# A change to a kernel

A Trainium2 kernel in raw Bass. Each change is traced through the code before it is run; then its result is given, and at the end why.

## The inputs

From the reference program:

~~~python
kernel_name = 'mk_adj_resnorm_d2_adj_r2_0e04cb'
~~~

The reference program's inputs, by name, type and shape:

~~~text
x: float32 [64, 128, 256]
adj: int32 [64, 128, 128]
L0_gnn_Wq: float32 [256, 256]
L0_gnn_Wk: float32 [256, 256]
L0_gnn_Wv: float32 [256, 256]
L0_gnn_Wo: float32 [256, 256]
L1_gnn_attn_w: float32 [3, 512]
L1_gnn_attn_b: float32 [3]
L1_gnn_W1: float32 [3, 256, 1024]
L1_gnn_b1: float32 [3, 1024]
L1_gnn_W2: float32 [3, 1024, 256]
L1_gnn_b2: float32 [3, 256]
L1_gnn_g1: float32 [3, 256]
L1_gnn_beta1: float32 [3, 256]
L1_gnn_g2: float32 [3, 256]
L1_gnn_beta2: float32 [3, 256]
~~~

## The kernel

This version passes the check below. Parts that the changes do not touch are left out, as marked.

~~~python
from contextlib import ExitStack
import concourse.bass as bass
from concourse import mybir
F32 = mybir.dt.float32
F32R = mybir.dt.float32r
I32 = mybir.dt.int32
ALU = mybir.AluOpType
ACT = mybir.ActivationFunctionType
P = 128
GROUP = 4
EPS = 1e-5
MASKED = -1e30
FFB = [0, 1, 2, 0, 1, 2, 0, 1]
START = 1
# ... lines 15 to 21 left out
def gnn_kernel(nc, x_in, xT_in, adj, Wq, Wk, Wv, Wo, attn_w, attn_b, W1, b1c, W2, b2, g1, g1c, beta1, beta1c, g2, beta2, out):
    B, N, D = x_in.shape
    L, _, F = W1.shape
# ... lines 25 to 28 left out
    NG = B // GROUP
    TOK = GROUP * N
    T = L * NG
    SCALE = 1.0 / float(DK) ** 0.5
    assert N == P and KT == 2 and TOK == 512 and FT == 8 and NG % 2 == 0
    hist = nc.dram_tensor("hist", [T + NG, GROUP, N, D], F32).ap()
    mask_hist = nc.dram_tensor("mask_hist", [NG, GROUP, N, N], F32).ap()
    x_g = x_in.rearrange("(t j) p d -> t j p d", j=GROUP)
    adj_g = adj.rearrange("(t j) p m -> t j p m", j=GROUP)
    out_g = out.rearrange("(t j) p d -> t j p d", j=GROUP)
    def layer_of(t):
        l = t >> (NG.bit_length() - 1)
        return l if isinstance(l, int) else nc.s_assert_within(
            l, 0, L - 1, skip_runtime_bounds_check_because="t is a step, below L * NG")
    def block_of(dram, t):
        return dram[bass.ds(t, 1)].rearrange("o j p d -> p (o j) d")
    with ExitStack() as whole:
        def tensor_maker(ctx, stage=""):
            return lambda name, shape, dt=F32: ctx.enter_context(nc.sbuf_tensor(stage + name, shape, dt))
        def sem_maker(ctx):
            return lambda *names: [ctx.enter_context(nc.semaphore(n)) for n in names]
        sb, sems = tensor_maker(whole), sem_maker(whole)
        ps = whole.enter_context(nc.psum_tensor("ps", [P, 8, 512], F32))
        ident = sb("ident", [P, P])
        b1_cols = sb("b1_cols", [P, L, FT])
        g1_cols = sb("g1_cols", [P, L, KT])
        beta1_cols = sb("beta1_cols", [P, L, KT])
        affine = sb("affine", [P, L, 5, D])
        b2_rows = sb("b2_rows", [P, L, D])
        half_neg = sb("half_neg", [P, GROUP])
        eps = sb("eps", [P, GROUP])
# ... lines 60 to 62 left out
        mv = [sb(f"mv{i}", [P, GROUP, 2]) for i in range(2)]
        inv = sb("inv", [P, 4, GROUP])
        xo = [sb(f"xo{i}", [P, GROUP, D]) for i in range(2)]
# ... lines 66 to 70 left out
        g_ld = sems("g_ld_even", "g_ld_odd")
        m_ld = sems("m_ld_even", "m_ld_odd")
        mask1_st = sems("mask1_st_even", "mask1_st_odd")
        mv_out, ln_chain, ln_out = sems("mv_out", "ln_chain", "ln_out")
        ident_set, const_ld, w_ld, aff_set = sems("ident_set", "const_ld", "w_ld", "aff_set")
        stored = sems("stored_even", "stored_odd")
# ... lines 77 to 80 left out
        def load_step(e, t, par, half):
            e.wait_ge(stored[par], START + 16 * (half + 1))
            e.dma_start(gx[par][:, :, 0:D], block_of(hist, t)).then_inc(g_ld[par], 16)
# ... lines 84 to 87 left out
            e.dma_start(gmask[par][:], block_of(mask_hist, t & (NG - 1))).then_inc(m_ld[par], 16)
# ... lines 89 to 91 left out
        def hold_dve(e, sem, value):
            e.wait_ge(sem, value)
            n = holds["dve"] = holds["dve"] + 1
            e.memset(fence_dve[:, n:n + 1], 0.0)
        def hold_pool(e, sem, value):
            e.wait_ge(sem, value)
            n = holds["pool"] = holds["pool"] + 1
            e.tensor_tensor(fence_pool[:, n:n + 1], half_neg[:, 0:1], half_neg[:, 0:1], ALU.add)
        def layernorm_on_pool(e, chain, n0, stats, inv, y, dest, done=None):
            e.tensor_tensor(inv[:, 0, :], stats[:, :, 1], eps[:], ALU.add).then_inc(chain, 1)
            e.tensor_scalar(inv[:, 1, :], stats[:, :, 0], -1.0, None, ALU.mult).then_inc(chain, 1)
            e.wait_ge(chain, n0 + 1)
            e.tensor_tensor(inv[:, 2, :], inv[:, 0, :], half_neg[:], ALU.pow).then_inc(chain, 1)
            e.wait_ge(chain, n0 + 3)
            e.tensor_tensor(inv[:, 3, :], inv[:, 1, :], inv[:, 2, :], ALU.mult).then_inc(chain, 1)
            hold_pool(e, chain, n0 + 4)
            for j in range(GROUP):
                last = e.tensor_scalar(dest[:, j, :], y[:, j, 0:D], inv[:, 2, j:j + 1], inv[:, 3, j:j + 1],
                                       ALU.mult, ALU.add)
            last.then_inc(chain if done is None else done, 1)
        def ln_group(e, t, par):
            e.wait_ge(mv_out, t + 1)
            layernorm_on_pool(e, ln_chain, 4 * t, mv[par], inv, y[par], xo[par], ln_out)
            e.wait_ge(ln_out, START + t + 1)
        with ExitStack() as ctx:
# ... lines 117 to 140 left out
            wa_ld = sems("wqk_ld", "wvo_ld")
            wa_split, xT_ld = sems("wa_split", "xT_ld")
            x_ld = sems("x_ld_even", "x_ld_odd")
            (masks_made, xT_hi_out, xT_lo_out, proj_made, proj_out, s_made, scored, exped,
             pT_made, pT_out_b, pT_out_a, pv_made, den_inv, rden_out, rdenT_made, rdenT_out, att_out,
             attT_hi_out, attT_lo_out, wo_made, y_out, bn_out, eye_made, eye_added) = sems(
# ... lines 147 to 154 left out
            def steps(e, body, first=0):
                with e.Fori(first, NG // 2 - 1) as q:
                    for par in range(2):
                        body(q, par, True, True)
                body(NG // 2 - 1, 0, True, False)
                body(NG // 2 - 1, 1, False, False)
# ... lines 161 to 169 left out
            def _(e):
                def load(t, par):
                    e.dma_start(xl[par][:], block_of(x_g, t)).then_inc(x_ld[par], 16)
                    e.dma_start(adjl[par][:], block_of(adj_g, t)).then_inc(x_ld[par], 16)
# ... lines 174 to 176 left out
                for sem in stored + mask1_st:
                    e.sem_inc(sem, START)
                def on_all(c):
                    return c.rearrange("(o l) d -> o l d", o=1).to_broadcast([P, L, D])
                def load_constants():
                    for n, c in ((0, g1), (1, beta1), (3, g2), (4, beta2)):
                        e.dma_start(affine[:, :, n, :], on_all(c)).then_inc(const_ld, 16)
# ... lines 184 to 189 left out
                e.dma_start(adjl[0][:], block_of(adj_g, 0)).then_inc(x_ld[0], 16)
                e.dma_start(xl[0][:], block_of(x_g, 0)).then_inc(x_ld[0], 16)
# ... lines 192 to 199 left out
                def body(q, par, more, xT_more=True):
                    t = 2 * q + par
                    e.wait_ge(masks_made, 2 * (t + 1))
                    e.dma_start(block_of(mask_hist, t), mask1[par][:]).then_inc(mask1_st[par], 16)
# ... lines 204 to 206 left out
                    if more:
                        e.wait_ge(y_out, START + GROUP * (t + 1))
                        load(t + 2, par)
                    if not isinstance(t, int) or t < NG - 1:
                        e.wait_ge(ln_out, START + t + 1)
                        e.dma_start(block_of(hist, t), xo[par][:]).then_inc(stored[par], 16)
                with e.Fori(0, NG // 2 - 2) as q:
                    for par in range(2):
                        body(q, par, True)
                body(NG // 2 - 2, 0, True)
                body(NG // 2 - 2, 1, True, False)
                for t in range(2):
                    e.wait_ge(mask1_st[t], START + 16)
                    load_step(e, t, t, 0)
                body(NG // 2 - 1, 0, False, False)
                body(NG // 2 - 1, 1, False, False)
                for par in range(2):
                    e.wait_ge(mask1_st[par], START + 16 * (NG // 2))
            @block.gpsimd
            def _(e):
# ... lines 227 to 230 left out
                e.memset(eps[:], EPS)
                e.memset(half_neg[:], -0.5).then_inc(eye_made, 1)
                e.sem_inc(ln_out, START)
                e.wait_ge(eye_made, 2)
                e.wait_ge(ident_set, 1)
                def score_mask(q1, par):
                    hold_pool(e, x_ld[par], 32 * (q1 + 1))
                    for j in range(GROUP):
                        ins = e.tensor_scalar(mask[par][:, j, :], adjl[par][:, j, :], 0.0, -MASKED, ALU.is_equal, ALU.mult)
                    ins.then_inc(masks_made, 1)
                def link_mask(q1, par, t1):
                    for j in range(GROUP):
                        ins = e.tensor_scalar(adj_f[:, j, :], adjl[par][:, j, :], 1.0, None, ALU.mult)
                    ins.then_inc(eye_added, 1)
                    e.wait_ge(eye_added, 2 * t1 + 1)
                    for j in range(GROUP):
                        ins = e.tensor_tensor(eye_sum[:, j, :], adj_f[:, j, :], ident[:], ALU.add)
                    ins.then_inc(eye_added, 1)
                    hold_pool(e, eye_added, 2 * t1 + 2)
                    hold_pool(e, mask1_st[par], START + 16 * q1)
                    for j in range(GROUP):
                        ins = e.tensor_scalar(mask1[par][:, j, :], eye_sum[:, j, :], 0.0, MASKED, ALU.is_le, ALU.mult)
                    ins.then_inc(masks_made, 1)
                PARTS = [(k, slice(n * TOK // 2, (n + 1) * TOK // 2)) for k in range(KT) for n in range(2)]
                def split_xT(t1, par):
                    hold_pool(e, xT_ld, 16 * (t1 + 1))
                    if not isinstance(t1, int) or t1 >= 2:
# ... lines 258 to 263 left out
                    for k, half in PARTS:
                        ins = e.tensor_tensor(lo[:, k, half], xT_raw[:, k, half], hi[:, k, half].bitcast(F32), ALU.subtract)
# ... lines 266 to 270 left out
                def body(q, par, a1, a2):
# ... lines 272 to 280 left out
                    if isinstance(t, int) and t == NG - 1:
                        e.wait_ge(const_ld, 16 * 8)
                        e.tensor_tensor(affine[:, :, 2, :], affine[:, :, 1, :], b2_rows[:], ALU.add).then_inc(aff_set, 1)
                        return
                    e.wait_ge(stored[par], START + 16 * q)
# ... lines 286 to 288 left out
            def _(e):
                e.wait_ge(ident_set, 1)
                def project(t1, par, n, parts=(0, 1)):
# ... lines 292 to 295 left out
                    if 0 in parts and (n >= 2 or not isinstance(t1, int) or t1):
# ... lines 297 to 322 left out
                def output_product(i, has2):
                    if has2:
                        e.wait_ge(scored, i + 3)
                    e.wait_ge(y_out, START + i)
# ... lines 327 to 330 left out
                def body(q, par, a1, a2, before=True):
                    t = 2 * q + par
                    for j, i, has1, (has2, t2, par2, j2) in graphs(q, par, a1):
                        e.wait_ge(exped, 2 * i + 1)
                        e.wait_ge(rdenT_out, START + i)
# ... lines 336 to 340 left out
                        e.wait_ge(att_out, START + i)
# ... lines 342 to 359 left out
                        if has2:
                            e.wait_ge(scored, i + 2)
                            e.wait_ge(y_out, START + i)
# ... lines 363 to 379 left out
            def _(e):
                e.sem_inc(rdenT_out, START)
# ... lines 382 to 415 left out
            def _(e):
                e.sem_inc(y_out, START)
                e.sem_inc(att_out, START)
                def split_weights(n):
                    pair = slice(2 * n, 2 * n + 2)
                    e.wait_ge(wa_ld[n], 32)
                    if n == 0:
                        e.tensor_scalar(w_hi[:, 0], w_raw[:, 0], -SCALE, None, ALU.mult)
                        e.tensor_copy(w_hi[:, 1], w_raw[:, 1]).then_inc(wa_split, 1)
                        e.wait_ge(wa_split, 1)
                        e.scalar_tensor_tensor(out=w_lo[:, 0], in0=w_raw[:, 0], scalar=-SCALE, in1=w_hi[:, 0].bitcast(F32),
                                               op0=ALU.mult, op1=ALU.subtract)
                        e.tensor_tensor(w_lo[:, 1], w_raw[:, 1], w_hi[:, 1].bitcast(F32), ALU.subtract).then_inc(wa_split, 1)
# ... lines 429 to 431 left out
                    e.tensor_tensor(w_lo[:, pair], w_raw[:, pair], w_hi[:, pair].bitcast(F32), ALU.subtract).then_inc(wa_split, 1)
                def masked_scores(i, t_, par, j):
                    if j == 0:
                        e.wait_ge(masks_made, 2 * t_ + 1)
                    hold_dve(e, s_made, i + 1)
                    for h in range(NH):
                        r, c = h % 4, h // 4
                        ins = e.tensor_tensor_reduce(out=probs[j % 2][:, h, :], in0=S[:, r, c * N:(c + 1) * N],
                                                     in1=mask[par][:, j, :], scale=1.0, scalar=-LOWEST,
                                                     op0=ALU.add, op1=ALU.min, accum_out=neg_peak[j % 2][:, h:h + 1])
                    ins.then_inc(scored, 1)
                def statistics(i, par, j):
                    e.wait_ge(y_out, START + i + 1)
                    e.bn_stats(stats[:, j, :], y[par][:, j, :]).then_inc(bn_out, 1)
                    if j == GROUP - 1:
                        hold_dve(e, bn_out, i + 1)
                        for n in range(GROUP):
                            ins = e.bn_aggr(mv[par][:, n, :], stats[:, n, :])
                        ins.then_inc(mv_out, 1)
                def residual(q, i, par, j, before):
                    if j == 0:
                        if before:
                            e.wait_ge(ln_out, START + 2 * q + par - 1)
                        e.wait_ge(x_ld[par], 32 * (q + 1))
                    e.wait_ge(wo_made, i + 1)
                    e.tensor_tensor(y[par][:, j, :], WO, xl[par][:, j, :], ALU.add).then_inc(y_out, 1)
                def body(q, par, a1, a2, before=True):
                    t = 2 * q + par
                    for j, i, _, (has2, t2, par2, j2) in graphs(q, par, a1):
# ... lines 461 to 473 left out
                        e.wait_ge(rdenT_out, START + i + 1)
                        e.wait_ge(pv_made, i + 1)
                        e.scalar_tensor_tensor(out=att[:].rearrange("p k n -> p (k n)"), in0=PB[0][:, 0:D], scalar=0.0,
                                               in1=rdenT[:].rearrange("p k n -> p (k n)"), op0=ALU.max, op1=ALU.mult).then_inc(att_out, 1)
                        e.wait_ge(att_out, START + i + 1)
                        e.tensor_copy(attT[0][:], att[:]).then_inc(attT_hi_out, 1)
                        e.wait_ge(attT_hi_out, i + 1)
                        e.tensor_tensor(attT[1][:], att[:], attT[0][:].bitcast(F32), ALU.subtract).then_inc(attT_lo_out, 1)
# ... lines 482 to 490 left out
                residual(NG // 2 - 1, B - 1, 1, GROUP - 1, True)
                statistics(B - 1, 1, GROUP - 1)
        with ExitStack() as ctx:
            sb = tensor_maker(ctx, "gnn_")
            W = [sb("w1_hi", [P, KT, F], F32R), sb("w1_lo", [P, KT, F], F32R)]
            V = [[sb(f"w2_hi{i}", [P, FT, D], F32R), sb(f"w2_lo{i}", [P, FT, D], F32R)] for i in range(2)]
            x, mask = gx, gmask
            warm = sb("warm", [P, 2])
            junk = sb("junk", [P, GROUP, 2, D])
            s_i = sb("s_i", [P, GROUP])
            s_j = sb("s_j", [P, GROUP])
            u = sb("u", [P, GROUP, N])
            top = sb("top", [P, GROUP])
            small = sb("small", [P, 4, GROUP])
            e1 = sb("e1", [P, GROUP, N])
            pT = sb("pT", [P, GROUP, N])
            rden = sb("grden", [P, GROUP])
            y1 = sb("res1", [P, GROUP, D])
            y2 = sb("res2", [P, GROUP, D])
            norm = sb("norm", [P, GROUP, D])
            n1 = sb("n1", [P, GROUP, D])
            hb = [sb(f"hb{i}", [P, GROUP, D]) for i in range(2)]
            hT = [sb("hT_hi", [P, KT, TOK], F32R), sb("hT_lo", [P, KT, TOK], F32R)]
            g = [sb("g_hi", [P, FT, TOK], F32R), sb("g_lo", [P, FT, TOK], F32R)]
            st1 = sb("st1", [P, GROUP, 6])
            st2 = sb("st2", [P, GROUP, 6])
            mv1 = sb("mv1", [P, GROUP, 2])
            mv2 = sb("mv2", [P, GROUP, 2])
            fin = [sb(f"fin{i}", [P, GROUP, D]) for i in range(2)]
            st3 = sb("st3", [P, GROUP, 6])
# ... lines 521 to 527 stand in the diff
            (w1_hi_set, w1_split, w2_hi_set, w2_split, x_ones, ff1_made, gelu_out, g_lo_out, pT_made, pT_out, agg_made, aij_out, sjT_made,
             u_out, bias_step, bias_out, exp_out, p_out, recip_out, y1_out, bn1_out, mv1_out, ln1, n1_out, hb_out,
             hT_made, hT_hi_out, hT_lo_out, ff2_made, y2_out, bn2_out, mv2_out, ln2, norm2_out, x_out) = sems(
                *("g_" + n for n in (
                    "w1_hi_set", "w1_split", "w2_hi_set", "w2_split", "x_ones", "ff1_made", "gelu_out", "g_lo_out", "pT_made", "pT_out",
                    "agg_made", "aij_out", "sjT_made", "u_out", "bias_step", "bias_out", "exp_out", "p_out",
                    "recip_out", "y1_out", "bn1_out", "mv1_out", "ln1", "n1_out", "hb_out", "hT_made", "hT_hi_out",
                    "hT_lo_out", "ff2_made", "y2_out", "bn2_out", "mv2_out", "ln2", "norm2_out", "x_out")))
            FF1 = [ps[:, i, :] for i in range(3)]
            FF2 = [ps[:, 3, 0:D], ps[:, 4, 0:D]]
            AGG = [ps[:, 5, :], ps[:, 6, :]]
            TB = ps[:, 7, :]
            shift, z = [TB[:, GROUP * i:GROUP * (i + 1)] for i in range(2)]
# ... lines 541 to 546 stand in the diff
                    with e.Fori(l * pairs, (l + 1) * pairs - peel_layer_end) as q:
                        for par in range(2):
                            body(q, par, 3, l, 0, 0)
                    if peel_layer_end:
                        for par in range(2):
                            body((l + 1) * pairs - 1, par, 3, l, 1 + par, 0)
                first = (L - 1) * pairs
                if peel_last_layer:
                    for par in range(2):
                        body(first, par, 3, L - 1, 0, 1 + par)
                with e.Fori(first + peel_last_layer, L * pairs - 2) as q:
                    for par in range(2):
                        body(q, par, 3, L - 1, 0, 3 if peel_last_layer else 0)
                for t in range(T - 4, T):
                    body(t // 2, t % 2, T - 1 - t, L - 1, 0, 3)
            def ahead(q, par, d):
                return 2 * q + (par + d), (par + d) % 2, q + (par + d) // 2
            block = ctx.enter_context(nc.Block())
            @block.sync
            def _(e):
                def load_fin(t, par):
                    e.dma_start(fin[par][:], block_of(hist, t - FIRST)).then_inc(fin_ld[par], 16)
                def load_ahead(q, par):
                    _, _, h1 = ahead(q, par, 1)
                    t3, p3, h3 = ahead(q, par, 3)
                    e.wait_ge(y1_out, GROUP * (2 * q + par + 2))
                    load_step(e, t3, p3, h3)
                def store_x(q, par):
                    t = 2 * q + par
                    e.wait_ge(x_out, t + 1)
                    e.dma_start(block_of(hist, t + NG), xo[par][:]).then_inc(stored[par], 16)
                def store_out(q, par):
                    t = 2 * q + par
                    n = t - FIRST
# ... lines 581 to 587 stand in the diff
                e.dma_start(block_of(hist, NG - 1), xo[1][:]).then_inc(stored[1], 16)
                for t in range(2):
                    e.dma_start(fin[t][:], block_of(hist, t)).then_inc(fin_ld[t], 16)
                e.wait_ge(y1_out, GROUP)
                load_step(e, 2, 0, 1)
                pairs = NG // 2
                def pair_of_steps(q):
                    load_ahead(q, 1)
                    store_x(q, 0)
                    load_ahead(q + 1, 0)
                    store_x(q, 1)
                load_ahead(0, 0)
                with e.Fori(0, L - 1) as l:
                    pair_of_steps(l * pairs)
                    e.wait_ge(w1_split, 2 * (l + 1))
                    load_w1(e, l + 1)
                    pair_of_steps(l * pairs + 1)
                    e.wait_ge(w2_split, l + 1)
                    load_w2(e, l + 1)
                    with e.Fori(2, pairs) as p:
                        pair_of_steps(l * pairs + p)
                first = (L - 1) * pairs
                load_ahead(first, 1)
                with e.Fori(first + 1, L * pairs - 2) as q:
                    for par in range(2):
# ... lines 613 to 623 stand in the diff
                    e.memset(x[par][:, :, D:XW], 1.0).then_inc(x_ones, 1)
                e.wait_ge(stored[1], START + 16 * (NG // 2 - 1))
                ln_group(e, NG - 1, 1)
                e.sem_inc(norm2_out, START)
                e.sem_inc(fin_out, START)
                e.sem_inc(norm3_out, START)
                e.wait_ge(aff_set, 1)
                def row(l, n):
                    return affine[:, bass.ds(l, 1), n, :].rearrange("p o d -> p (o d)")
                def ln_attention(t1, par1):
                    l = layer_of(t1)
                    if not isinstance(t1, int):
                        e.wait_ge(hT_made, 2 * t1)
                    e.wait_ge(mv1_out, t1 + 1)
                    layernorm_on_pool(e, ln1, 5 * t1, mv1, inv, y1, n1, n1_out)
                    e.wait_ge(n1_out, t1 + 1)
                    for j in range(GROUP):
                        ins = e.tensor_tensor(hb[par1][:, j, :], n1[:, j, :], row(l, 0), ALU.mult)
                    ins.then_inc(ln1, 1)
                    e.wait_ge(ln1, 5 * t1 + 5)
                    for j in range(GROUP):
                        ins = e.tensor_tensor(hb[par1][:, j, :], hb[par1][:, j, :], row(l, 2), ALU.add)
                    ins.then_inc(hb_out, 1)
                    e.wait_ge(hb_out, t1 + 1)
                def ln_ffn(t, par, half, last_layer):
                    l = layer_of(t)
                    e.wait_ge(mv2_out, t + 1)
                    layernorm_on_pool(e, ln2, 5 * t, mv2, inv, y2, norm, norm2_out)
                    e.wait_ge(norm2_out, START + t + 1)
                    for j in range(GROUP):
                        ins = e.tensor_tensor(norm[:, j, :], norm[:, j, :], row(l, 3), ALU.mult)
                    ins.then_inc(ln2, 1)
                    e.wait_ge(ln2, 5 * t + 5)
                    e.wait_ge(stored[par], START + 16 * (T // 2 if last_layer else half + NG // 2))
                    for j in range(GROUP):
                        ins = e.tensor_tensor(xo[par][:, j, :], norm[:, j, :], row(l, 4), ALU.add)
                    ins.then_inc(x_out, 1)
                    e.wait_ge(x_out, t + 1)
                def first_w2_lo():
                    hi, lo = V[0]
                    e.wait_ge(w2_hi_set, 1)
                    for m in range(FT):
                        ins = e.tensor_tensor(lo[:, m, :], w2_raw[:, m, :], hi[:, m, :].bitcast(F32), ALU.subtract)
                    ins.then_inc(w2_split, 1)
                def final_sum(t, par, half):
                    e.wait_ge(fin_ld[par], 16 * (half - FIRST // 2 + 1))
                    for j in range(GROUP):
                        ins = e.tensor_tensor(fin[par][:, j, :], fin[par][:, j, :], xo[par][:, j, :], ALU.add)
                    ins.then_inc(fin_sum, 1)
                def final_factors(t1, par1, reused):
                    n = t1 - FIRST
                    e.wait_ge(mv3_out, n + 1)
                    e.tensor_tensor(inv3[:, 0, :], mv3[:, :, 1], eps[:], ALU.add).then_inc(ln3, 1)
                    if reused:
                        e.wait_ge(fin_out, START + n - 1)
                    e.wait_ge(ln3, 3 * n + 1)
                    e.tensor_tensor(affine3[par1][:, 0, :], inv3[:, 0, :], half_neg[:], ALU.pow).then_inc(ln3, 1)
# ... lines 681 to 693 stand in the diff
                first_w2_lo()
                ln_attention(0, 0)
                steps(e, body, peel_layer_end=True, peel_last_layer=True)
                final_factors(T - 1, 1, True)
            @block.tensor
            def _(e):
                def probs_T(t1):
                    e.wait_ge(p_out, t1 + 1)
                    for j in range(GROUP):
                        mm = e.transpose(TB[:, j * N:(j + 1) * N], e1[:, j, :], ident[:])
                    mm.then_inc(pT_made, 1)
                def aggregate(t1, par1, j):
                    if j == 0:
                        e.wait_ge(pT_out, t1 + 1)
                    if j >= 2:
                        e.wait_ge(y1_out, GROUP * t1 + j - 1)
                    e.matmul(AGG[j % 2][:, 0:XW], pT[:, j, :], x[par1][:, j, :], start=True, stop=True).then_inc(agg_made, 1)
                def spread_sj(t2):
                    e.wait_ge(aij_out, t2 + 1)
                    e.wait_ge(pT_out, t2 - 1)
                    for j in range(GROUP):
                        mm = e.transpose(TB[:, j * N:(j + 1) * N], s_j[:, j:j + 1].to_broadcast([P, N]), ident[:])
                    mm.then_inc(sjT_made, 1)
                def transpose_h(t1):
                    e.wait_ge(n1_out, t1 + 1)
                    for k in range(KT):
                        for j in range(GROUP):
                            mm = e.transpose(HT[k][:, j * N:(j + 1) * N], n1[:, j, k * P:(k + 1) * P], ident[:])
                        mm.then_inc(hT_made, 1)
                def ffn2(t, j, more, layer):
                    W2 = V[layer % 2]
                    e.wait_ge(y2_out, START + GROUP * t + (j - 1 if j >= 2 else 0))
                    terms = [(m, a, b) for m in range(FT) for a, b in ((0, 0), (0, 1), (1, 0))]
                    for n, (m, a, b) in enumerate(terms):
                        if j == 2 and m == FT // 2 and (a, b) == (0, 0) and more >= 1:
                            if more >= 2:
# ... lines 730 to 736 left out
                def body(q, par, more, layer, last_pair, final):
# ... lines 738 to 741 left out
                    if more >= 1:
                        probs_T(t1)
                    e.wait_ge(w1_split, 2 * (layer + 1))
                    for m in range(FT):
# ... lines 746 to 749 left out
                        if more >= 1:
                            for j in {0: (0, 1), 3: (2,), 4: (3,)}.get(m, ()):
                                aggregate(t1, p1, j)
                        if more >= 2 and m == 5:
                            spread_sj(t + 2)
                    e.wait_ge(w2_split, layer + 1)
                    for j in range(GROUP):
                        ffn2(t, j, more, layer)
# ... lines 758 to 773 left out
            def _(e):
# ... lines 775 to 783 left out
                def gelu_table(n):
                    e.activation(warm[:, n:n + 1], half_neg[:, 0:1], ACT.Gelu)
# ... lines 786 to 792 left out
                def final_norm(t0, par):
                    e.wait_ge(norm3_out, START + t0 - FIRST + 1)
                    for j in range(GROUP):
                        ins = e.activation(fin[par][:, j, :], fin[par][:, j, :], ACT.Identity,
                                           bias=affine3[par][:, 1, j:j + 1], scale=affine3[par][:, 0, j:j + 1])
                    ins.then_inc(fin_out, 1)
# ... lines 799 to 805 left out
                def body(q, par, more, layer, last_pair, final):
                    t = 2 * q + par
                    l = layer_of(t)
                    if par == 0:
                        gelu_table(0)
                    if more >= 1:
                        copy_pT(t + 1)
                    for m in range(FT):
                        e.wait_ge(ff1_made, 8 * t + m + 1)
                        bias = b1_cols[:, bass.ds(l, 1), m]
                        e.activation(g[0][:, m, :], FF1[FFB[m]], ACT.Gelu, bias=bias)
                        e.activation(FF1[FFB[m]], FF1[FFB[m]], ACT.Gelu, bias=bias).then_inc(gelu_out, 1)
                    if more >= 2:
                        exps(t + 2)
                    if final == 3:
                        final_norm(t - 2, par)
                    if last_pair == 1:
                        split_w2_hi(layer + 1)
                    if last_pair == 2:
                        split_w1_hi(layer + 1)
                    if more >= 1:
                        hT_hi(t + 1)
                        if par == 0:
                            gelu_table(1)
                split_w1_hi(0)
                split_w2_hi(0)
                exps(0)
                copy_pT(0)
                exps(1)
# ... lines 835 to 841 stand in the diff
                    if j == 0:
                        e.wait_ge(g_ld[par2], 32 * (half2 + 1))
                        if not isinstance(t2, int) or t2:
                            e.wait_ge(sjT_made, t2)
                    for n, s in ((0, s_i), (1, s_j)):
                        ins = e.tensor_tensor_reduce(out=junk[:, j, n, :], in0=x[par2][:, j, 0:D], in1=aw[par2][:, n, :],
                                                     scale=1.0, scalar=0.0, op0=ALU.mult, op1=ALU.add,
                                                     accum_out=s[:, j:j + 1])
                    if j == GROUP - 1:
                        ins.then_inc(aij_out, 1)
                def masked_sums(t2, par2, half2):
                    e.wait_ge(m_ld[par2], 32 * (half2 + 1))
                    hold_dve(e, sjT_made, t2 + 1)
                    for j in range(GROUP):
                        ins = e.tensor_tensor_reduce(out=u[:, j, :], in0=TB[:, j * N:(j + 1) * N], in1=mask[par2][:, j, :],
                                                     scale=1.0, scalar=LOWEST, op0=ALU.add, op1=ALU.max,
                                                     accum_out=top[:, j:j + 1])
                    ins.then_inc(u_out, 1)
                def attention_shifts(t2, par2):
                    e.wait_ge(aij_out, t2 + 1)
                    e.wait_ge(u_out, t2 + 1)
                    e.tensor_scalar(shift, s_i[:], ab[par2][:, 0:1], None, ALU.add).then_inc(bias_step, 1)
                    e.wait_ge(bias_step, 3 * t2 + 1)
                    e.tensor_tensor(z, shift, top[:], ALU.add)
                    e.tensor_tensor(small[:, 0, :], shift, top[:], ALU.add).then_inc(bias_step, 1)
                    e.wait_ge(bias_step, 3 * t2 + 2)
                    e.scalar_tensor_tensor(out=small[:, 1, :], in0=z, scalar=0.2, in1=small[:, 0, :],
                                           op0=ALU.mult, op1=ALU.max).then_inc(bias_step, 1)
                    e.wait_ge(bias_step, 3 * t2 + 3)
                    e.tensor_tensor(small[:, 2, :], shift, small[:, 1, :], ALU.subtract)
                    e.scalar_tensor_tensor(out=small[:, 3, :], in0=shift, scalar=0.2, in1=small[:, 1, :],
                                           op0=ALU.mult, op1=ALU.subtract).then_inc(bias_out, 1)
# ... lines 874 to 877 left out
                def residual1(t1, par1, j):
# ... lines 879 to 883 left out
                    e.scalar_tensor_tensor(out=y1[:, j, :], in0=bank[:, 0:D], scalar=rden[:, j:j + 1],
                                           in1=x[par1][:, j, 0:D], op0=ALU.mult, op1=ALU.add).then_inc(y1_out, 1)
                def stats1(t1, j):
                    e.wait_ge(y1_out, GROUP * t1 + j + 1)
                    e.bn_stats(st1[:, j, :], y1[:, j, :]).then_inc(bn1_out, 1)
                def mean_variance1(t1):
                    hold_dve(e, bn1_out, GROUP * (t1 + 1))
                    for j in range(GROUP):
                        ins = e.bn_aggr(mv1[:, j, :], st1[:, j, :])
                    ins.then_inc(mv1_out, 1)
                def residual2(t, par, j):
                    n = GROUP * t + j
                    if j == 0:
                        e.wait_ge(hb_out, t + 1)
                        e.wait_ge(norm2_out, START + t)
                    e.wait_ge(ff2_made, n + 1)
                    e.tensor_tensor(y2[:, j, :], FF2[j % 2], hb[par][:, j, :], ALU.add).then_inc(y2_out, 1)
                def stats2(t, j):
                    e.wait_ge(y2_out, START + GROUP * t + j + 1)
                    e.bn_stats(st2[:, j, :], y2[:, j, :]).then_inc(bn2_out, 1)
                def gelu_lo(t, m):
                    e.wait_ge(gelu_out, 8 * t + m + 1)
                    e.tensor_tensor(g[1][:, m, :], FF1[FFB[m]], g[0][:, m, :].bitcast(F32), ALU.subtract).then_inc(g_lo_out, 1)
                def hT_lo(t1):
                    for k in range(KT):
                        e.wait_ge(hT_hi_out, 2 * t1 + k + 1)
                        e.tensor_tensor(hT[1][:, k, :], HT[k], hT[0][:, k, :].bitcast(F32), ALU.subtract).then_inc(hT_lo_out, 1)
                def final_statistics(q, par):
                    t1, p1, _ = ahead(q, par, -1)
                    n = t1 - FIRST
                    e.wait_ge(fin_sum, n + 1)
                    for j in range(GROUP):
                        ins = e.bn_stats(st3[:, j, :], fin[p1][:, j, :])
                    ins.then_inc(bn3_out, 1)
                    e.wait_ge(norm3_out, START + n)
                    hold_dve(e, bn3_out, n + 1)
# ... lines 920 to 925 stand in the diff
                    for m in range(0, FT, 2):
                        ins = e.tensor_tensor(lo[:, m:m + 2, :], w2_raw[:, m:m + 2, :], hi[:, m:m + 2, :].bitcast(F32),
                                              ALU.subtract)
                    ins.then_inc(w2_split, 1)
                def split_w1_lo(l, k):
                    e.wait_ge(w1_hi_set, KT * l + k + 1)
                    e.tensor_tensor(W[1][:, k, :], w1_raw[:, k, :], W[0][:, k, :].bitcast(F32), ALU.subtract).then_inc(w1_split, 1)
                def body(q, par, more, layer, last_pair, final):
                    t = 2 * q + par
# ... lines 935 to 940 stand in the diff
                            e.wait_ge(n1_out, t1)
                        if more >= 1 and m < GROUP:
                            residual1(t1, p1, m)
                        if more >= 1 and 1 <= m <= GROUP:
                            stats1(t1, m - 1)
                        if more >= 1 and m == GROUP:
                            mean_variance1(t1)
                        if more >= 2 and m == 5:
# ... lines 949 to 954 stand in the diff
                    if more >= 3 and final < 2:
                        attention_sums(t3, p3, h3, 0)
                        attention_sums(t3, p3, h3, 1)
                    if more >= 2:
                        probs_max(t2)
                    residual2(t, par, 1)
                    if more >= 3 and final >= 2:
                        attention_sums(t3, p3, h3, 0)
                        attention_sums(t3, p3, h3, 1)
                    if last_pair == 1:
                        split_w2_lo(layer + 1)
                    if last_pair == 2:
                        split_w1_lo(layer + 1, 0)
                        split_w1_lo(layer + 1, 1)
                    residual2(t, par, 2)
                    if more >= 1:
                        hT_lo(t1)
                    if more >= 3:
                        attention_sums(t3, p3, h3, 2)
                        attention_sums(t3, p3, h3, 3)
                    for j in range(3):
                        stats2(t, j)
                    residual2(t, par, 3)
                    stats2(t, 3)
                    hold_dve(e, bn2_out, GROUP * (t + 1))
                    for j in range(GROUP):
                        ins = e.bn_aggr(mv2[:, j, :], st2[:, j, :])
                    ins.then_inc(mv2_out, 1)
                e.sem_inc(y2_out, START)
                for j in range(GROUP):
                    attention_sums(0, 0, 0, j)
                masked_sums(0, 0, 0)
                attention_shifts(0, 0)
                probs_max(0)
                split_w1_lo(0, 0)
                split_w1_lo(0, 1)
                for j in range(GROUP):
                    residual1(0, 0, j)
                    stats1(0, j)
                mean_variance1(0)
                for j in range(GROUP):
                    attention_sums(1, 1, 0, j)
                masked_sums(1, 1, 0)
                attention_shifts(1, 1)
                probs_max(1)
                hT_lo(0)
# ... lines 1001 to 1007 stand in the diff
    from concourse.bass_utils import run_bass_kernel_spmd
    nc = bacc.Bacc("TRN2", target_bir_lowering=False, num_devices=1)
    names = ["x", "adj", "L0_gnn_Wq", "L0_gnn_Wk", "L0_gnn_Wv", "L0_gnn_Wo", "L1_gnn_attn_w", "L1_gnn_attn_b",
             "L1_gnn_W1", "L1_gnn_b1", "L1_gnn_W2", "L1_gnn_b2", "L1_gnn_g1", "L1_gnn_beta1", "L1_gnn_g2",
             "L1_gnn_beta2"]
    arrays, args = {}, []
    def columns(c):
        c = np.asarray(c)
        return c.reshape(c.shape[0], -1, P).transpose(2, 0, 1).reshape(P, -1)
    x = np.asarray(inputs["x"])
    B, N, D = x.shape
    laid = dict(inputs)
    laid["xT"] = (x.reshape(B // GROUP, GROUP, N, D // P, P).transpose(0, 4, 3, 1, 2)
                  .reshape(B // GROUP, P, D // P * GROUP * N))
    names.insert(1, "xT")
    for name, after in (("g1", "L1_gnn_g1"), ("beta1", "L1_gnn_beta1")):
        laid[name + "c"] = columns(inputs[after])
        names.insert(names.index(after) + 1, name + "c")
    laid["b1c"] = columns(inputs["L1_gnn_b1"])
    names[names.index("L1_gnn_b1")] = "b1c"
    for name in names:
        a = np.ascontiguousarray(laid[name])
        arrays[f"in_{name}"] = a
        args.append(nc.dram_tensor(f"in_{name}", a.shape, mybir.dt.from_np(a.dtype), kind="ExternalInput").ap())
    out = nc.dram_tensor("out", arrays["in_x"].shape, F32, kind="ExternalOutput").ap()
# ... lines 1033 to 1035 left out
~~~

## The check

Each version is built for the chip and then run in the instruction-level simulator with its race detector on. The run must end, and the outputs must be finite and agree with the reference within bounds. A version can fail by a data race, a semaphore race, a deadlock, NaN or inf, wrong values, a read of memory that it has not written, or a refusal by the build. The simulator fills memory that was never written with NaN and refuses most reads of bytes that still belong to an earlier tile.

## Change 1, to the kernel above

~~~diff
--- before.py
+++ after.py
@@ -521,7 +521,11 @@
             mv3 = sb("mv3", [P, GROUP, 2])
             inv3 = sb("inv3", [P, 2, GROUP])
             affine3 = [sb(f"affine3_{i}", [P, 2, GROUP]) for i in range(2)]
+            inv_last = sb("inv_last", [P, 4, GROUP])
             fin_ld = sems("fin_ld_even", "fin_ld_odd")
+            skip_ld, skip_set, mv2_last, var_set, rstd2_last, u_last, sum_last, mv3_last, rstd3_last, out_last = sems(
+                "skip_ld", "skip_set", "mv2_last", "var_set", "rstd2_last", "u_last", "sum_last", "mv3_last",
+                "rstd3_last", "out_last")
             out_stored = sems("out_stored_even", "out_stored_odd")
             fin_sum, bn3_out, mv3_out, ln3, norm3_out, fin_out = sems(
                 "fin_sum", "bn3_out", "mv3_out", "ln3", "norm3_out", "fin_out")
@@ -541,6 +545,7 @@
             e2 = TB
             HT = [TB, AGG[0]]
             FIRST = (L - 1) * NG
+            skip, last_out = x[T % 2], xo[(T - 1) % 2]
             def steps(e, body, peel_layer_end=False, peel_last_layer=False):
                 pairs = NG // 2
                 for l in range(L - 1):
@@ -581,7 +586,7 @@
                     half = q - FIRST // 2
                     e.wait_ge(fin_out, START + n + 1)
                     e.dma_start(block_of(out_g, n), fin[par][:]).then_inc(out_stored[par], 16)
-                    if not isinstance(q, int) or t + 2 < T:
+                    if not isinstance(q, int) or t + 2 < T - 1:
                         e.wait_ge(out_stored[par], 16 * (half + 1))
                         load_fin(t + 2, par)
                 e.wait_ge(ln_out, START + NG)
@@ -613,11 +618,18 @@
                         load_ahead(q, par)
                         store_out(q - 1, par)
                 load_ahead(L * pairs - 2, 0)
-                for t in range(T - 6, T):
+                for t in range(T - 6, T - 1):
                     store_out(t // 2, t % 2)
+                    if t == T - 5:
+                        e.wait_ge(y1_out, GROUP * (T - 1))
+                        e.dma_start(skip[:, :, 0:D], block_of(hist, NG - 1)).then_inc(skip_ld, 16)
+                for j in range(GROUP):
+                    e.wait_ge(out_last, j + 1)
+                    e.dma_start(block_of(out_g, NG - 1)[:, j, :], last_out[:, j, :]).then_inc(out_stored[1], 16)
                 for par in range(2):
                     e.wait_ge(stored[par], START + 16 * T // 2)
-                    e.wait_ge(out_stored[par], 16 * NG // 2)
+                e.wait_ge(out_stored[0], 16 * NG // 2)
+                e.wait_ge(out_stored[1], 16 * (NG // 2 - 1 + GROUP))
             @block.gpsimd
             def _(e):
                 for par in range(2):
@@ -681,13 +693,26 @@
                     e.tensor_scalar(inv3[:, 1, :], mv3[:, :, 0], -1.0, None, ALU.mult).then_inc(ln3, 1)
                     e.wait_ge(ln3, 3 * n + 3)
                     e.tensor_tensor(affine3[par1][:, 1, :], inv3[:, 1, :], affine3[par1][:, 0, :], ALU.mult).then_inc(norm3_out, 1)
+                def last_rstd(mv, made, n, j, done):
+                    e.wait_ge(made, j + 1)
+                    e.tensor_tensor(inv_last[:, n, j:j + 1], mv[:, j, 1:2], eps[:, 0:1], ALU.add).then_inc(var_set, 1)
+                    e.wait_ge(var_set, 2 * j + n // 2 + 1)
+                    e.tensor_tensor(inv_last[:, n + 1, j:j + 1], inv_last[:, n, j:j + 1], half_neg[:, 0:1], ALU.pow).then_inc(done, 1)
                 def body(q, par, more, layer, last_pair, final):
                     if more >= 1:
                         t1, p1, _ = ahead(q, par, 1)
                         ln_attention(t1, p1)
                     if final >= 2:
                         t1, p1, _ = ahead(q, par, -1)
+                        if more == 0:
+                            last_rstd(mv2, mv2_last, 0, 0, rstd2_last)
                         final_factors(t1, p1, final == 3)
+                    if more == 0:
+                        for j in range(GROUP):
+                            if j:
+                                last_rstd(mv2, mv2_last, 0, j, rstd2_last)
+                            last_rstd(mv3, mv3_last, 2, j, rstd3_last)
+                        return
                     ln_ffn(2 * q + par, par, q, final >= 1)
                     if final >= 1:
                         final_sum(2 * q + par, par, q)
@@ -835,7 +860,6 @@
                 hT_hi(0)
                 steps(e, body, peel_layer_end=True, peel_last_layer=True)
                 final_norm(T - 2, 0)
-                final_norm(T - 1, 1)
             @block.vector
             def _(e):
                 def attention_sums(t2, par2, half2, j):
@@ -920,6 +944,45 @@
                     for j in range(GROUP):
                         ins = e.bn_aggr(mv3[:, j, :], st3[:, j, :])
                     ins.then_inc(mv3_out, 1)
+                def last_skip():
+                    e.wait_ge(skip_ld, 16)
+                    for j in range(GROUP):
+                        ins = e.tensor_tensor(skip[:, j, 0:D], skip[:, j, 0:D], affine[:, L - 1, 4, :], ALU.add)
+                    ins.then_inc(skip_set, 1)
+                def last_scaled(t, par, j):
+                    residual2(t, par, j)
+                    stats2(t, j)
+                    hold_dve(e, bn2_out, GROUP * t + j + 1)
+                    e.bn_aggr(mv2[:, j, :], st2[:, j, :]).then_inc(mv2_last, 1)
+                    e.wait_ge(mv2_last, j + 1)
+                    e.scalar_tensor_tensor(out=y1[:, j, :], in0=y2[:, j, :], scalar=mv2[:, j, 0:1],
+                                           in1=affine[:, L - 1, 3, :], op0=ALU.subtract, op1=ALU.mult).then_inc(u_last, 1)
+                def last_sum(j):
+                    if j == 0:
+                        e.wait_ge(skip_set, 1)
+                    e.wait_ge(u_last, j + 1)
+                    e.wait_ge(rstd2_last, j + 1)
+                    e.scalar_tensor_tensor(out=last_out[:, j, :], in0=y1[:, j, :], scalar=inv_last[:, 1, j:j + 1],
+                                           in1=skip[:, j, 0:D], op0=ALU.mult, op1=ALU.add).then_inc(sum_last, 1)
+                    e.wait_ge(sum_last, j + 1)
+                    e.bn_stats(st3[:, j, :], last_out[:, j, :]).then_inc(bn3_out, 1)
+                    hold_dve(e, bn3_out, NG - 1 + j + 1)
+                    e.bn_aggr(mv3[:, j, :], st3[:, j, :]).then_inc(mv3_last, 1)
+                def last_norm(j):
+                    e.wait_ge(mv3_last, j + 1)
+                    e.wait_ge(rstd3_last, j + 1)
+                    e.tensor_scalar(last_out[:, j, :], last_out[:, j, :], mv3[:, j, 0:1], inv_last[:, 3, j:j + 1],
+                                    ALU.subtract, ALU.mult).then_inc(out_last, 1)
+                def last_outputs(t, q, par):
+                    last_scaled(t, par, 0)
+                    final_statistics(q, par)
+                    e.wait_ge(norm3_out, START + NG - 1)
+                    last_sum(0)
+                    for j in range(1, GROUP):
+                        last_scaled(t, par, j)
+                        last_norm(j - 1)
+                        last_sum(j)
+                    last_norm(GROUP - 1)
                 def split_w2_lo(l):
                     hi, lo = V[l % 2]
                     e.wait_ge(w2_hi_set, l + 1)
@@ -935,6 +998,8 @@
                     t1, p1, _ = ahead(q, par, 1)
                     t2, p2, h2 = ahead(q, par, 2)
                     t3, p3, h3 = ahead(q, par, 3)
+                    if more == 0:
+                        last_skip()
                     for m in range(FT):
                         gelu_lo(t, m)
                         if more >= 1 and m == 0:
@@ -949,6 +1014,9 @@
                             masked_sums(t2, p2, h2)
                         if more >= 2 and m == 6:
                             attention_shifts(t2, p2)
+                    if more == 0:
+                        last_outputs(t, q, par)
+                        return
                     residual2(t, par, 0)
                     if final >= 2:
                         final_statistics(q, par)
@@ -1001,7 +1069,6 @@
                 for j in range(GROUP):
                     attention_sums(2, 0, 1, j)
                 steps(e, body, peel_layer_end=True, peel_last_layer=True)
-                final_statistics(T // 2, 0)
 def kernel(**inputs):
     import numpy as np
     import concourse.bacc as bacc
~~~

### Trace

1. The diff, hunk by hunk.
 - 521: new SBUF tensor `inv_last` [P,4,GROUP], 64 bytes per partition, and ten semaphores `skip_ld` to `out_last`.
 - 541: aliases `skip = x[T % 2]` and `last_out = xo[(T-1) % 2]`. T is even, so these are `gx[0]` and `xo[1]`.
 - 581: `store_out` does not load `fin` for step T-1.
 - 613: sync stores up to T-2, loads `hist[NG-1]` into `skip`, stores the last block in four pieces, and has new end waits.
 - 681: pool gains `last_rstd`; its body at `more == 0` does not call `ln_ffn` or `final_sum`.
 - 835: ACT loses `final_norm(T - 1, 1)`.
 - 920: DVE gains `last_skip`, `last_scaled`, `last_sum`, `last_norm`, `last_outputs`.
 - 935 and 949: the DVE body at `more == 0` calls them and returns.
 - 1001: DVE loses the trailing `final_statistics(T // 2, 0)`.

2. Load into `skip`. Does the DMA overwrite `x[0]` while step T-2 still uses it? Sync waits `y1_out >= GROUP * (T - 1)`. `residual1(T-2)` raises `y1_out` to 4(T-2)+4 = 4(T-1), the same form as `load_ahead`, which waits GROUP*(t+2) before it loads t+3. The last `load_step` is `load_ahead(L * pairs - 2, 0)`, t3 = T-4+3 = T-1, into `x[1]`. No later load enters `x[0]`. The count is reached in body T-3, where t1 = T-2. The preceding `store_out(T-5)` needs `final_norm(T-5)`, which ACT runs in body T-3. DVE waits `skip_ld` only in body T-1, so there is no cycle.

3. `fin` loads and output stores. `store_out(T-4)` loads T-2 because T-2 < T-1; `store_out(T-3)` loads nothing. The loop ends at t = T-7 and the unrolled part covers T-6 to T-2. `out_stored[0]` receives NG/2 stores. `out_stored[1]` receives NG/2-1 plus 4, as in `16 * (NG // 2 - 1 + GROUP)`. The four stores in flight share one semaphore, but the only wait after them is for the full total. Closed.

4. `last_out = xo[1]`. Its last pool reader is `final_sum(T-3)`. DVE waited for `fin_sum` of T-3 in body T-2. The older hist stores of `xo[1]` were awaited by pool in `ln_ffn` (`START + 16 * (T // 2)`) before that. Each slice is stored only after `out_last >= j+1`, and `last_norm(j)` is the last write of slice j. Closed.

5. Reused buffers `y1`, `mv2`, `st2`. `residual2(T-1, 1, 0)` waits `hb_out >= T`, so pool has finished `ln_attention(T-1)`, which read `y1`. It also waits `norm2_out >= START + T-1`, so `ln_ffn(T-2)` is past `mv2` and `y2`. `bn2_out` reaches 4(T-1)+j+1, equal to the `hold_dve` value. `mv2[:, j, 0:1]` is read as a pointer scalar after `mv2_last >= j+1`, a semaphore wait. The Trainium skill's page "VectorE: DVE Perf Modes" says that such a same-engine read is stale with neither a semaphore nor an intervening op. Closed.

6. `affine` rows 3 and 4 are now read by DVE. They come from the `const_ld` DMAs. Pool waits `const_ld` 16*8 before `aff_set`, and DVE reaches this code after pool's later `hb_out`. Ordered.

7. `last_rstd` counts. `var_set` is expected at 2j + n//2 + 1. The calls run (n=0,j=0) → 1, (2,0) → 2, (0,1) → 3, (2,1) → 4, up to (2,3) → 8. Each raises it once just before its wait. The operands are [P,1] SBUF slices, and the ALU ops are those `layernorm_on_pool` already uses on this engine. Closed.

8. Interleaving in body T-1.
 - DVE `last_scaled(0)` gives `mv2_last` 1. Pool then gives `rstd2_last` 1 and enters `final_factors(T-2, 0, True)`, n = NG-2, which waits `mv3_out >= NG-1`.
 - DVE `final_statistics` for T-2 waits `fin_sum >= NG-1`, given by `final_sum(T-2)`, and `norm3_out >= START+NG-2`, given by pool body T-2. It raises `mv3_out` to NG-1.
 - The pool's wait on `fin_out >= START+NG-3` is met by `final_norm(T-4)` in ACT body T-2. `norm3_out` then reaches START+NG-1, and DVE starts `last_sum(0)`.
 - `bn3_out` was NG-1, so NG-1+j+1 matches. `rstd3[0]`, `rstd2[1]`, `rstd3[1]` follow in the order DVE needs: `last_scaled(1)`, `last_norm(0)`, `last_sum(1)`.
 - Last trip: `last_norm(3)` waits `rstd3_last >= 4`, pool's final `last_rstd`. Body T-1 itself completes.

9. Arithmetic. `y1` = (y2 - mean)·g2, then times rstd plus (hist + beta2). This equals the old norm·g2 + beta2 + fin. The final (v - mean3)·rstd3 is the old Identity activation. Values agree up to rounding.

10. Removed blocks and their waits. `final_norm(T-1, 1)` waited `norm3_out >= START+NG`, and `store_out(T-1)` waited `fin_out`; both are gone. The removed `final_statistics(T // 2, 0)` had t1 = T-1, waited `fin_sum >= NG` and raised `mv3_out` to NG. Is anything left that waits for that count?

11. The pool block's tail is printed as `steps(e, body, peel_layer_end=True, peel_last_layer=True)` and then `final_factors(T - 1, 1, True)`. Does a hunk remove that call? The pool hunk is `-681,13 +693,26`: it covers old lines 681 to 693 and ends at `final_sum(2 * q + par, par, q)`. The next is `-835,7 +860,6`. The shift of 12 before the pool hunk plus its 13 added lines is 25, and 835 + 25 = 860, so nothing between lines 694 and 834 changes. The tail starts at 694, so the call stays at line 697.

12. That call has n = T-1-FIRST = NG-1 and begins `e.wait_ge(mv3_out, n + 1)`, so it waits for NG. The only increment printed for `mv3_out` is in `final_statistics`. It is called for t1 = FIRST (body FIRST+1, final = 2) through t1 = T-2 (body T-1), which is NG-1 times, once each. For step T-1 the new `last_sum` increments `mv3_last` instead. `mv3_out` stops at NG-1.

13. Does anything release it? DVE ends after `steps`, ACT after `final_norm(T - 2, 0)`, and sync after its totals; none increments `mv3_out`. Pool stays at its wait after the last `rstd3_last`. The outputs may all be in DRAM, yet the gpsimd stream never ends.

14. Weighing. The reused buffers and the interleaving of body T-1 close, and no race or wrong value was found. The leftover `final_factors(T - 1, 1, True)` waits for NG on a semaphore that ends at NG-1, on every schedule. Forecast: the run does not end, because pool hangs on `mv3_out`.

Verdict before the run: it deadlocks (chance of passing: 3 in 100).

### Result

The version deadlocked.

~~~text
DeadlockException: Deadlock detected!
simulate(): machine quiescent with 6 timeline(s) still parked — deadlock:
  The program has branches, so an instruction said to be still to come may never run.
  Core 0: PL is stuck at I-4829 (TensorTensor, kernel.py:688): mv3_out (Sem161) is 15 and must be >= 16. Everything found on this core that adds to it has run; DVE I-10352 (BNStatsAggregate, kernel.py:945) is the last in program order.
  Core 0: PE is stuck at I-10434 (EventSemaphore, just after kernel.py:759): barrier_Pool_Activation_PE_DVE_SP_release (Sem97) is 0 and must be >= 1. PL I-10441 (EventSemaphore) would add 4, but comes 8 instructions after I-4829, where PL is stuck.
  Core 0: SP is stuck at I-10438 (EventSemaphore): barrier_Pool_Activation_PE_DVE_SP_release (Sem97) is 0 and must be >= 1. PL I-10441 (EventSemaphore) would add 4, but comes 8 instructions after I-4829, where PL is stuck.
  Core 0: ACT is stuck at I-10432 (EventSemaphore, just after kernel.py:821): barrier_Pool_Activation_PE_DVE_SP_release (Sem97) is 0 and must be >= 1. PL I-10441 (EventSemaphore) would add 4, but comes 8 instructions after I-4829, where PL is stuck.
  Core 0: DVE is stuck at I-10436 (EventSemaphore, just after kernel.py:974): barrier_Pool_Activation_PE_DVE_SP_release (Sem97) is 0 and must be >= 1. PL I-10441 (EventSemaphore) would add 4, but comes 8 instructions after I-4829, where PL is stuck.
~~~

## Trying a fix

Steps 11 to 13 of the trace found this fault: PL is stuck at line 688, the first instruction of the leftover `final_factors(T - 1, 1, True)`, because `mv3_out` is 15, which is NG-1, and must be >= 16, which is NG. The other engines only wait for the closing barrier.

~~~diff
--- before.py
+++ after.py
@@ -720,5 +720,4 @@
                 ln_attention(0, 0)
                 steps(e, body, peel_layer_end=True, peel_last_layer=True)
-                final_factors(T - 1, 1, True)
             @block.tensor
             def _(e):
~~~

Step T-1 now takes its factors from `last_rstd`, and no remaining wait asks for `norm3_out` at START + NG, so the call has no reader left. Pool then reaches the barrier. The message shows every other engine already there, so all their waits were met. No count or buffer changes. What remains includes the comparison of the outputs, which the deadlock hid; the arithmetic of the last block matches the old one up to rounding. Chance of passing: 93 in 100.

The patched version passed the check.

The run confirms that the leftover `final_factors(T - 1, 1, True)` was the one obstacle to passing the check; the patched version was not run on a chip. The patch cures the fault: the wait goes together with the work behind it. It gives up no overlap and no part of the change, because `final_norm(T - 1, 1)`, which used the factors, was already gone.

## Why change 1 failed

The deciding rule is arithmetic in the code: a wait above the total of all increments cannot be met. In the kernel before the change, the trailing `final_statistics(T // 2, 0)` supplied the increment that the tail call needed. A chip would hang as well. The Trainium skill's page "Debugging Trainium Hangs" lists unsatisfiable semaphore waits as a cause of hangs.

The trace in hindsight. Steps 11 and 12 decided it, and both hold: the hunk offsets show that the tail call survives, and the count of increments falls one short of its wait.

Step 12 counted only printed increments of `mv3_out`. The message closes that doubt, since it finds no further one still to run. Step 13's picture of pool alone holding up the end also holds.

The patched version keeps every other line of the change, so the closings in steps 2 to 9 agree with its pass in the simulator; that settles nothing about the chip.

To carry over. When the last step of a pipelined loop is moved to a new path, list every prologue and tail call of the old path on each engine, and compare each remaining wait's value with the total of the increments left after the deletions.
